# Transformer block with layer norm, causal attention, expert router and LoRA

A Trainium2 kernel in raw Bass, and a series of changes to it. Each change is traced through the code, then its result is given.

For each of two batches, q and k are projected, split into three bf16 parts, written to DRAM and loaded back as stacked 96-row operands for eight groups of four heads, with three stack copies in rotation. Score "units" go from `pe` through a ring of three PSUM banks to `dve`, which takes row maxima one group ahead, the first `EARLY` units two groups ahead. The maxima enter the transposed score matmuls as two extra rows against rows of -1, so `act` can exponentiate directly, `pool` masks the diagonal blocks, and `pe` multiplies by v with a ones column that gives the softmax denominator. Semaphores order every hand-over: `s_filled` and `s_emptied` count ring items, `s_pair` and `s_pair_free` count pairs of score banks. The output projection, second norm, router and expert stage follow the group loop.

## The inputs

The reference program's inputs, by name, type and shape:

~~~text
L0_attn_x: float32 [2, 1024, 512]
L0_attn_Wq: float32 [512, 512]
L0_attn_bq: float32 [512]
L0_attn_Wk: float32 [512, 512]
L0_attn_bk: float32 [512]
L0_attn_Wv: float32 [512, 512]
L0_attn_bv: float32 [512]
L0_attn_Wo: float32 [512, 512]
L0_attn_bo: float32 [512]
L0_ffn_router_w: float32 [8, 512]
L0_ffn_router_b: float32 [8]
L0_ffn_A: float32 [8, 16, 512]
L0_ffn_Bm: float32 [8, 512, 16]
~~~

## The kernel

This version passes the check below. Parts that the changes do not touch are left out, as marked.

~~~python
from contextlib import ExitStack
import concourse.bass as bass
from concourse import mybir
ALU = mybir.AluOpType
ACT = mybir.ActivationFunctionType
AX = mybir.AxisListType
F32 = mybir.dt.float32
BF16 = mybir.dt.bfloat16
P = 128
BATCH, L, D = 2, 1024, 512
H, HD = 32, 16
E, R, TOP = 8, 16, 2
ER = E * R
LORA_SCALE = 8.0 / R
EPS = 1e-5
Q_SCALE = HD ** -0.5
TT = L // P
KC = D // P
HG = 4
NG = H // HG
CH = 512
NCH = L // CH
TPC = CH // P
SLOT = P // HG
NEG = -1e30
LOW = -3e38
PARTS = 3
Q_PART = (0, 0, 0, 1, 1, 2)
K_PART = (0, 1, 2, 0, 1, 0)
TERMS = HD * len(Q_PART)
MROWS = 2
STEPS = [(c, kb, CH - P * max(0, kb - TPC * c)) for c in range(NCH) for kb in range(TPC * (c + 1))]
NS = len(STEPS)
DIAG = [kb >= TPC * c for c, kb, _ in STEPS]
ND = sum(DIAG)
LAST = [max(s for s in range(NS) if STEPS[s][0] == c) for c in range(NCH)]
UNITS = []
for _i in (0, 7, 1, 6, 2, 5, 3, 4):
    for _j in range(HG):
        for _c in range(_i // TPC):
            UNITS.append((_i, _j, _c * CH, CH, False))
        UNITS.append((_i, _j, (_i // TPC) * CH, P * (_i % TPC + 1), True))
NU = len(UNITS)
DIAG_UNITS = [v for v in range(NU) if UNITS[v][4]]
PV_LAG = 2
NSPLIT = 2 * KC * NCH
STACK_DMAS = 2 * len(Q_PART)
BODY = 3
LOOPS = (NG - 2) // BODY
UNIT_STEPS = 9
EARLY = 9
def cut(units, steps):
    step_cost = [STEPS[s][2] + P for s in steps]
    unit_cost = [UNITS[v][3] + P for v in units]
    dealt, v = {}, 0
    for x, s in enumerate(steps):
        start = v
        while v < len(units) and sum(unit_cost[:v + 1]) * sum(step_cost) <= sum(unit_cost) * sum(step_cost[:x + 1]):
            v += 1
        dealt[s] = units[start:v]
    assert v == len(units)
    return dealt
DEALT = {**cut(range(EARLY, NU), range(UNIT_STEPS)), **cut(range(EARLY), range(UNIT_STEPS, NS))}
def units_of(s):
    return [("unit" if s < UNIT_STEPS else "early", v) for v in DEALT[s]]
LAST_UNIT_STEP = UNIT_STEPS - 1
OT_PREV_STEP, OT_STEP, MT_STEP = PV_LAG, LAST[0] + PV_LAG + 1, LAST_UNIT_STEP + 1
RING = 3
MT_PLACE = 2
def step_items(s):
    items = units_of(s)
    return items[:MT_PLACE] + ["max rows"] + items[MT_PLACE:] if s == MT_STEP else items
RING_ITEMS = [x for s in range(NS) for x in step_items(s)]
HEAD_ITEMS = NU + 1 + EARLY
GROUP_ITEMS = len(RING_ITEMS)
RING_ROW = HEAD_ITEMS + (NG - 1) * GROUP_ITEMS
assert GROUP_ITEMS * BODY % RING == 0
def ring_base(g):
    return HEAD_ITEMS + g * GROUP_ITEMS
def ring_slot(r, at):
    return (HEAD_ITEMS + r * GROUP_ITEMS + at) % RING
def pair_items(first):
    items = []
    for s in range(NS):
        items += [("scores", s, 0), ("scores", s, 1)]
        if s == OT_PREV_STEP and not first:
            items.append("out of the group before")
        if s == OT_STEP:
            items.append("out")
    return items
PAIR_GROUP = 2 * NS + NCH
PAIR_ROW = NG * PAIR_GROUP
assert PAIR_GROUP % 2 == 0
def pair_base(g, first):
    return 0 if first else g * PAIR_GROUP - 1
def pair_slot(k, first):
    return (pair_base(1, first) + k) % 2
def unit_places(first):
    if first:
        places = {v: v - EARLY for v in range(EARLY)}
    else:
        places = {v: RING_ITEMS.index(("early", v)) - GROUP_ITEMS for v in range(EARLY)}
    places.update({x[1]: k for k, x in enumerate(RING_ITEMS) if x[0] == "unit"})
    return places
ROUTER_OPS = 22
RT_EXP = 3
PB = 3
XR = 4
JUNK = 2
PROJ_BANK, PROJ_BANKS = 2, 4
ST_BANK = 2
NPROJ = NSPLIT + TT
LAPS = [len(range(r, NG, BODY)) for r in range(BODY)]
POOL_CONSTS = 10
VEC_CONSTS = 3 + E
FIRST_MAX, LAST_MAX = NSPLIT // KC + 5, NPROJ - 4
def head_items(u):
    if FIRST_MAX <= u <= LAST_MAX:
        n, k = LAST_MAX + 1 - FIRST_MAX, u - FIRST_MAX
        return [("unit", v) for v in range(NU * k // n, NU * (k + 1) // n)]
    if u == LAST_MAX + 1:
        return ["max rows"]
    n, k = NPROJ - 2 - LAST_MAX, u - LAST_MAX - 2
    return [("early", v) for v in range(EARLY * k // n, EARLY * (k + 1) // n)] if k >= 0 else []
def split_unit(u):
    return u // (2 * NCH), u % 2, u // 2 % NCH
def tiles_before(u):
    if u == 0:
        return range(0, TPC)
    return range(TPC + 2 * (u - 1), TPC + 2 * u) if u <= 2 else range(0)
def block_kernel(nc, x, wq, bq, wk, bk, wv, bv, wo, bo, rw, rb, la, lb, out):
    parts = nc.dram_tensor("qk_parts", [BATCH, 2, PARTS, D, L], BF16).ap()
    with ExitStack() as ctx:
        def sb(name, shape, dt=F32):
            return ctx.enter_context(nc.sbuf_tensor(name, shape, dt))
        def sem(name):
            return ctx.enter_context(nc.semaphore(name))
        ident = sb("ident", [P, P])
        ident_b = sb("ident_b", [P, P], BF16)
        strip = sb("strip", [P, CH])
        w_sb = {n: sb(f"w{n}_sb", [P, KC, D]) for n in "qkvo"}
        la_sb = sb("la_sb", [P, KC, ER + E])
# ... lines 143 to 145 left out
        bv_row = sb("bv_row", [P, D])
        bo_row = sb("bo_row", [P, D])
        rb_row = sb("rb_row", [P, E])
        rank = sb("rank", [P, TT, E])
        x_in = sb("x_in", [P, XR, D])
        ln_stat = sb("ln_stat", [P, 2, 6])
        ln_mv = sb("ln_mv", [P, 2, 2])
        ln_var = sb("ln_var", [P, 2])
        ln_rstd = sb("ln_rstd", [P, 2])
        minus_half = sb("minus_half", [P, 1])
        xh = sb("xh", [P, 2, D])
        xhT = sb("xhT", [P, KC, L])
        att = xhT[:, :, :].rearrange("p a b -> p (a b)").rearrange("p (t d) -> p t d", t=TT)
        qf = sb("qf", [P, 2, CH])
        rest = sb("rest", [P, 2, CH])
        split = sb("split", [P, 2, PARTS, CH], BF16)
        v_sb = sb("v_sb", [P, TT, D])
        x2 = v_sb
        vg = sb("vg", [P, BODY, TT, HG, SLOT])
        qs = sb("qs", [P, BODY, HG, L], BF16)
        ks = sb("ks", [P, BODY, HG, L], BF16)
        mx = sb("mx", [P, BODY, NCH, HG * TT])
        mf = sb("mf", [P, HG * TT])
        mb = sb("mb", [P, P], BF16)
        mt = sb("mt", [P, P], BF16)
        junk = sb("junk", [P, JUNK, CH], BF16)
        pt = sb("pt", [P, PB, HG, CH])
        oT = sb("oT", [P, NCH, CH])
        rden = sb("rden", [P, NCH, HG * TPC])
        minus_one = sb("minus_one", [P, TPC])
        turned = sb("turned", [P, NCH, CH])
        attT = sb("attT", [P, 2, KC, P])
        x2T = att[:, :, :].rearrange("p t (k c) -> p t k c", k=KC)
        pt_flat = pt[:, :, :, :].rearrange("p a b c -> p (a b c)")
        hw = pt_flat[:, 0:TT * ER].rearrange("p (t n) -> p t n", t=TT)
        hwT = sb("hwT", [P, 2, TPC, P])
        rt = sb("rt", [P, 7, TT, E])
        rs = sb("rs", [P, 8, TT])
        banks = ctx.enter_context(nc.psum_tensor("banks", [P, 8, CH], F32))
        O_BANK = 6
        LOGIT_BANK, H_BANK = 6, 2
        RING_BANKS = (0, 1, 7)
        s_w = {n: sem(f"w_{n}_loaded") for n in "qkvo"}
# ... lines 189 to 191 left out
        s_parts = [sem(f"parts_written{k}") for k in range(4)]
        s_stack = [sem(f"stack_loaded{i}") for i in range(BODY)]
        s_mrow = sem("max_rows_loaded")
        s_y = sem("y_stored")
        s_pool = sem("pool_consts")
        s_vec = sem("vector_consts")
        s_bias = sem("biases_loaded")
        s_bias_q = sem("bias_scaled")
# ... lines 200 to 215 left out
        s_neg = sem("minus_one_rows_copied")
        s_mf = sem("row_max")
        s_m1 = sem("row_max_part1")
        s_mb = sem("row_max_parts")
# ... lines 220 to 241 left out
        SMALL = 16 * 6
        def group_loop(eng, b, group):
            group(b * NG, 0, 0, True, False)
            with eng.Fori(0, LOOPS) as k:
                for q in range(BODY):
                    g = k * BODY + (1 + q)
                    group(b * NG + g, g, (1 + q) % BODY, False, False)
            group(b * NG + (NG - 1), NG - 1, (NG - 1) % BODY, False, True)
        block = ctx.enter_context(nc.Block())
        @block.sync
        def _(sp):
            with sp.Fori(0, BATCH) as b:
                parts_b = parts[bass.ds(b, 1)]
                x_b = x[bass.ds(b, 1)]
                for i in range(TT):
                    if i >= XR:
                        sp.wait_ge(s_xh, b * (2 * TT) + (i - XR + 1))
                    sp.dma_start(x_in[:, i % XR, :], x_b[0, i * P:(i + 1) * P, :]).then_inc(s_x[i % XR], 16)
                def store_parts(u):
                    t, w, c = split_unit(u)
                    sp.wait_ge(s_q1, b * NSPLIT + u + 1)
                    sp.wait_ge(s_q3, b * NSPLIT + u + 1)
                    dst = parts_b[0, w, :, t * P:(t + 1) * P, c * CH:(c + 1) * CH].rearrange("s d l -> d s l")
                    sp.dma_start(dst, split[:, u % 2, :, :]).then_inc(s_parts[u % 4], 16)
                def load_block(g, r, k):
                    w, n = k // len(Q_PART), k % len(Q_PART)
                    dst, part = ((qs, Q_PART[n]), (ks, K_PART[n]))[w]
                    src = parts_b[0, w, part, bass.ds(g * (HG * HD), HG * HD), :]
                    sp.dma_start(dst[n * HD:(n + 1) * HD, r, :, :],
                                 src.rearrange("(j d) l -> d j l", j=HG)).then_inc(s_stack[r], 16)
                def load_stack(g, r):
                    for k in range(STACK_DMAS):
                        load_block(g, r, k)
                def load_max_rows(g, r):
                    k = ring_base(g - 1) + RING_ITEMS.index("max rows") if g else NU
                    sp.wait_ge(s_emptied, b * RING_ROW + (k + 1))
                    for m in range(MROWS):
                        sp.dma_start(qs[TERMS + m:TERMS + m + 1, r, :, :].rearrange("p j l -> p (j l)"),
                                     mt[m * HG * TT:(m + 1) * HG * TT, :]).then_inc(s_mrow, 16)
                per_unit = 4
                blocks = [(g, k) for g in range(BODY) for k in range(STACK_DMAS)]
                for u in range(NSPLIT):
                    store_parts(u)
                    if u < NSPLIT // KC:
                        continue
                    for g, k in blocks[(u - NSPLIT // KC) * per_unit:(u - NSPLIT // KC + 1) * per_unit]:
                        if k == 0:
                            t = g * KC // NG
                            for q in range(4):
                                sp.wait_ge(s_parts[q], b * (16 * NSPLIT // 4) + 16 * (t + 1))
                            sp.nop(nofuse=True)
                        load_block(g, g, k)
                for k in range(4):
                    sp.wait_ge(s_parts[k], b * (16 * NSPLIT // 4) + 16 * KC)
                sp.nop(nofuse=True)
                load_max_rows(0, 0)
                for g in range(NG - BODY):
                    load_max_rows(g + 1, (g + 1) % BODY)
                    sp.wait_ge(s_pair, b * PAIR_ROW + pair_base(g + 1, False))
                    load_stack(g + BODY, g % BODY)
                for g in range(NG - BODY + 1, NG):
                    load_max_rows(g, g % BODY)
                for i in range(TT):
                    if i >= XR:
                        sp.wait_ge(s_x2, b * TT + (i - XR + 1))
                    sp.dma_start(x_in[:, i % XR, :], x_b[0, i * P:(i + 1) * P, :]).then_inc(s_x[i % XR], 16)
                sp.wait_ge(s_x2, b * TT + TT)
                sp.nop(nofuse=True)
            sp.wait_ge(s_y, BATCH * TT * 16 + 1)
        @block.gpsimd
        def _(pool):
# ... lines 313 to 324 left out
            pool.memset(vg[:, :, :, :, HD:HD + 1], 1.0).then_inc(s_pool, 1)
            pool.wait_ge(s_pool, POOL_CONSTS)
            pool.wait_ge(s_vec, VEC_CONSTS)
            for i in range(BODY):
                first = 1 if i == 0 else 0
# ... lines 330 to 332 left out
            with pool.Fori(0, BATCH) as b:
                def copy_v(n, g, r):
                    pool.tensor_copy(vg[:, r, :, :, 0:HD],
                                     v_sb[:, :, bass.ds(g * (HG * HD), HG * HD)].rearrange("p t (j d) -> p t j d", j=HG)
                                     ).then_inc(s_vg, 1)
                def inverse_deviation(m):
                    pool.wait_ge(s_var, b * (2 * TT) + (m + 1))
                    pool.tensor_tensor(out=ln_rstd[:, m % 2:m % 2 + 1], in0=ln_var[:, m % 2:m % 2 + 1],
                                       in1=minus_half[:, :], op=ALU.pow).then_inc(s_rstd, 1)
# ... lines 342 to 346 left out
                def normalise(n, g, c, k):
                    pool.wait_ge(s_pair_free, b * PAIR_ROW + k + 1)
                    src = turned[:, c, :].rearrange("p (t j s) -> p t j s", t=TPC, j=HG)
                    inverse = rden[:, c, :].rearrange("p (t j) -> p t j", t=TPC)
                    pool.tensor_tensor(out=inverse, in0=src[:, :, :, HD],
                                       in1=minus_one[:, :].unsqueeze(2).to_broadcast([P, TPC, HG]),
                                       op=ALU.pow).then_inc(s_rd, 1)
                    pool.wait_ge(s_rd, n * NCH + (c + 1))
                    dst = att[:, c * TPC:(c + 1) * TPC, bass.ds(g * (HG * HD), HG * HD)]
                    pool.tensor_tensor(out=dst.rearrange("p t (j d) -> p t j d", j=HG), in0=src[:, :, :, 0:HD],
                                       in1=inverse.unsqueeze(3).to_broadcast([P, TPC, HG, HD]),
                                       op=ALU.mult).then_inc(s_on, 1)
                def group(n, g, r, first, last):
                    items, base = pair_items(first), pair_base(g, first)
                    for s in range(NS):
                        if s == OT_PREV_STEP + 1 and not first:
                            normalise(n - 1, g - 1, 1, base + items.index("out of the group before"))
                        if s == OT_STEP + 1:
                            normalise(n, g, 0, base + items.index("out"))
                        if DIAG[s]:
                            pool.wait_ge(s_pair_free, b * PAIR_ROW + base + items.index(("scores", s, 1)) + 1)
                            pool.nop(nofuse=True)
                            blk = pt[:, s % PB, :, 0:P]
                            pool.affine_select(out=blk, in_=blk, compare_op=ALU.is_ge, fill=0.0, base=0,
                                               pattern=[[0, HG], [1, P]], channel_multiplier=-1).then_inc(s_mask, 1)
                        if s == LAST[0] + 1 and not last:
                            copy_v(n + 1, g + 1, (r + 1) % BODY)
                group_loop(pool, b, group)
                normalise(b * NG + (NG - 1), NG - 1, 1, PAIR_ROW - 1)
                for i in range(TT):
                    pool.wait_ge(s_x[i % XR], b * (16 * 2 * TT // XR) + 16 * (TT // XR + i // XR + 1))
# ... lines 378 to 384 left out
        def _(act):
            def load_weight(n, w):
                act.dma_start(w_sb[n][:, :, :], w.rearrange("(k p) n -> p k n", p=P)).then_inc(s_w[n], 16)
# ... lines 388 to 404 left out
            with act.Fori(0, BATCH) as b:
                def copy_transposed(i):
                    act.wait_ge(s_xT, b * (2 * TT) + (i + 1))
                    act.activation(xhT[:, :, i * P:(i + 1) * P], banks[:, i % 2, :].rearrange("p (k c) -> p k c", k=KC),
                                   ACT.Copy).then_inc(s_xTc, 1)
# ... lines 410 to 428 left out
                def copy_out(n, c):
                    act.wait_ge(s_pv, n * NS + (LAST[c] + 1))
                    act.activation(oT[:, c, :], banks[:, O_BANK, :], ACT.Copy).then_inc(s_ot, 1)
                def copy_turned(n, c, k, slot):
                    act.wait_ge(s_pair, b * PAIR_ROW + k + 1)
                    act.activation(turned[:, c, :], banks[:, ST_BANK + 2 * slot, :], ACT.Copy).then_inc(s_pair_free, 1)
                def group(n, g, r, first, last):
                    items, base = pair_items(first), pair_base(g, first)
                    for s, (c, kb, w) in enumerate(STEPS):
                        for hp in range(2):
                            k = items.index(("scores", s, hp))
                            bank = ST_BANK + 2 * pair_slot(k, first)
                            act.wait_ge(s_pair, b * PAIR_ROW + base + k + 1)
                            if not (first and s < PB):
                                act.wait_ge(s_pv, n * NS + (s - PB + 1))
                            act.activation(pt[:, s % PB, 2 * hp:2 * hp + 2, 0:w],
                                           banks[:, bank:bank + 2, 0:w], ACT.Exp).then_inc(s_pair_free, 1)
                            if hp == 0 and s == PV_LAG - 1 and not first:
                                copy_out(n - 1, 1)
                            if hp == 0 and s == LAST[0] + PV_LAG:
                                copy_out(n, 0)
                        if s == OT_PREV_STEP and not first:
                            k = items.index("out of the group before")
                            act.wait_ge(s_on, n * NCH - 1)
                            copy_turned(n - 1, 1, base + k, pair_slot(k, first))
                        if s == OT_STEP:
                            k = items.index("out")
                            if not first:
                                act.wait_ge(s_on, n * NCH - 1)
                            copy_turned(n, 0, base + k, pair_slot(k, first))
                group_loop(act, b, group)
                copy_out(b * NG + (NG - 1), 1)
                act.wait_ge(s_on, b * (NG * NCH) + (NG * NCH - 2))
                copy_turned(b * NG + (NG - 1), 1, PAIR_ROW - 1, (PAIR_ROW - 1) % 2)
                for i in range(TT + 3):
                    if i < TT:
                        act.wait_ge(s_aT, b * TT + (i + 1))
                        if i >= 2:
                            act.wait_ge(s_wo, b * TT + (i - 1))
                        act.activation(attT[:, i % 2, :, :], banks[:, i % 2, :].rearrange("p (k c) -> p k c", k=KC),
                                       ACT.Copy).then_inc(s_aTc, 1)
                    if 0 <= i - 3 < TT:
                        a = i - 3
                        act.wait_ge(s_xT, b * (2 * TT) + (TT + a + 1))
                        act.activation(x2T[:, a, :, :], banks[:, 4 + a % 2, :].rearrange("p (k c) -> p k c", k=KC),
                                       ACT.Copy).then_inc(s_xTc, 1)
                act.wait_ge(s_rt, b * ROUTER_OPS + RT_EXP)
                act.activation(rt[:, 2, :, :], rt[:, 1, :, :], ACT.Exp).then_inc(s_re, 1)
                for q in range(TT // TPC):
                    act.wait_ge(s_hT, b * (TT // TPC) + (q + 1))
                    act.activation(hwT[:, q, :, :], banks[:, q, :].rearrange("p (t c) -> p t c", t=TPC),
                                   ACT.Copy).then_inc(s_hTc, 1)
                out_b = out[bass.ds(b, 1)]
                for i in range(TT):
                    act.wait_ge(s_out, b * TT + (i + 1))
                    act.dma_start(out_b[0, i * P:(i + 1) * P, :], x2[:, i, :]).then_inc(s_y, 16)
        @block.vector
        def _(dve):
            dve.memset(mx[:, :, :, :], LOW).then_inc(s_vec, 1)
            dve.memset(mb[:, :], 0.0).then_inc(s_vec, 1)
            dve.memset(ks[TERMS:TERMS + MROWS, 0, 0, :], -1.0).then_inc(s_vec, 1)
            for e in range(E):
                dve.memset(rank[:, :, e:e + 1], float(E - e)).then_inc(s_vec, 1)
            dve.nop(nofuse=True).then_inc(s_y, 1)
            dve.wait_ge(s_vec, VEC_CONSTS)
            dve.wait_ge(s_pool, POOL_CONSTS)
            with dve.Fori(0, BATCH) as b:
                def moments(src, m):
                    k = m % 2
                    dve.bn_stats(ln_stat[:, k, :], src).then_inc(s_stat, 1)
                    dve.wait_ge(s_stat, b * (2 * TT) + (m + 1))
                    dve.nop(nofuse=True)
                    dve.bn_aggr(ln_mv[:, k, :], ln_stat[:, k, :]).then_inc(s_aggr, 1)
                    dve.wait_ge(s_aggr, b * (2 * TT) + (m + 1))
                    dve.tensor_scalar(ln_var[:, k:k + 1], ln_mv[:, k, 1:2], EPS, None, ALU.add).then_inc(s_var, 1)
                def normed(src, i, m):
                    k = m % 2
                    dve.wait_ge(s_rstd, b * (2 * TT) + (m + 1))
                    if i >= 2:
                        dve.wait_ge(s_xT, b * (2 * TT) + (m - 1))
                    dve.tensor_scalar(xh[:, k, :], src, ln_mv[:, k, 0:1], ln_rstd[:, k:k + 1],
                                      ALU.subtract, ALU.mult).then_inc(s_xh, 1)
                for i in range(TT + 1):
                    if i < TT:
                        dve.wait_ge(s_x[i % XR], b * (16 * 2 * TT // XR) + 16 * (i // XR + 1))
                        moments(x_in[:, i % XR, :], i)
                    if i:
                        normed(x_in[:, (i - 1) % XR, :], i - 1, i - 1)
                def filled(k):
                    dve.wait_ge(s_filled, b * RING_ROW + k + 1)
                def unit_max(rr, v, base, at, slot):
                    i, j, k0, w, diag = UNITS[v]
                    dst = mx[:, rr, k0 // CH, j * TT + i:j * TT + i + 1]
                    bank = banks[:, RING_BANKS[slot(at[v])], :]
                    filled(base + at[v])
                    if diag:
                        m = DIAG_UNITS.index(v)
                        if m >= JUNK:
                            dve.wait_ge(s_emptied, b * RING_ROW + base + (at[DIAG_UNITS[m - JUNK]] + 1))
                        dve.nop(nofuse=True)
                        dve.tensor_tensor_reduce(junk[:, m % JUNK, 0:w], bank[:, 0:w], strip[:, CH - w:CH],
                                                 1.0, LOW, ALU.add, ALU.max, dst).then_inc(s_emptied, 1)
                    else:
                        dve.tensor_reduce(dst, bank, AX.X, ALU.max).then_inc(s_emptied, 1)
                def max_parts(n, rr, base, at):
                    def row_max():
                        dve.wait_ge(s_emptied, b * RING_ROW + base + (at[NU - 1] + 1))
                        dve.tensor_tensor(out=mf[:, :], in0=mx[:, rr, 0, :], in1=mx[:, rr, 1, :], op=ALU.max).then_inc(s_mf, 1)
                    def part_1():
                        dve.wait_ge(s_mf, n + 1)
                        dve.tensor_copy(mb[:, 0:HG * TT], mf[:, :]).then_inc(s_m1, 1)
                    def part_2():
                        dve.wait_ge(s_m1, n + 1)
                        dve.tensor_tensor(out=mb[:, HG * TT:2 * HG * TT], in0=mf[:, :], in1=mb[:, 0:HG * TT],
                                          op=ALU.subtract).then_inc(s_mb, 1)
                    return [row_max, part_1, part_2]
                def copy_max_rows(k, slot):
                    filled(k)
                    dve.tensor_copy(mt[0:MROWS * HG * TT, :],
                                    banks[0:MROWS * HG * TT, RING_BANKS[slot], :].bitcast(BF16)[:, 0:P]).then_inc(s_emptied, 1)
                def split_rest(u):
                    k = u % 2
                    def rest_1():
                        dve.wait_ge(s_qf, b * NSPLIT + (u + 1))
                        dve.wait_ge(s_q1, b * NSPLIT + (u + 1))
                        dve.tensor_tensor(out=rest[:, k, :], in0=qf[:, k, :], in1=split[:, k, 0, :],
                                          op=ALU.subtract).then_inc(s_r1, 1)
                    def part_2():
                        dve.wait_ge(s_r1, b * NSPLIT + (u + 1))
                        dve.tensor_copy(split[:, k, 1, :], rest[:, k, :]).then_inc(s_q2, 1)
                    def part_3():
                        dve.wait_ge(s_q2, b * NSPLIT + (u + 1))
                        dve.tensor_tensor(out=split[:, k, 2, :], in0=rest[:, k, :], in1=split[:, k, 1, :],
                                          op=ALU.subtract).then_inc(s_q3, 1)
                    return [rest_1, part_2, part_3]
                def copy_v(i):
                    def add_bias():
                        if i == 0:
                            dve.wait_ge(s_small, SMALL)
                            dve.wait_ge(s_y, b * (TT * 16) + 1)
                        dve.wait_ge(s_proj, b * NPROJ + (NSPLIT + i + 1))
                        dve.tensor_tensor(out=v_sb[:, i, :], in0=banks[:, PROJ_BANK + (NSPLIT + i) % PROJ_BANKS, :],
                                          in1=bv_row[:, :], op=ALU.add).then_inc(s_v, 1)
                    return [add_bias]
                own = {v: v for v in range(NU)}
                for u in range(NPROJ + 1):
                    jobs = []
                    if 0 <= u - 1 < NSPLIT:
                        jobs = split_rest(u - 1)
                    elif u - 1 >= NSPLIT:
                        jobs = copy_v(u - 1 - NSPLIT)
                    items = head_items(u) if u < NPROJ else []
                    for k in range(max(len(jobs), len(items))):
                        if k < len(jobs):
                            jobs[k]()
                        if k >= len(items):
                            continue
                        if items[k] == "max rows":
                            copy_max_rows(NU, NU % RING)
                        elif items[k][0] == "unit":
                            unit_max(0, items[k][1], 0, own, lambda at: at % RING)
                            if items[k][1] == NU - 1:
                                for operation in max_parts(b * NG, 0, 0, own):
                                    operation()
                        else:
                            unit_max(1, items[k][1], NU + 1, own, lambda at: (NU + 1 + at) % RING)
                def group(n, g, r, first, last):
                    if last:
                        return
                    base, places = ring_base(g), unit_places(first)
                    early = {x[1]: k for k, x in enumerate(RING_ITEMS) if x[0] == "early"}
                    def slot(k):
                        return ring_slot(r, k)
                    left = []
                    for k, x in enumerate(RING_ITEMS):
                        if x[0] == "unit":
                            unit_max((r + 1) % BODY, x[1], base, places, slot)
                            if x[1] == NU - 1:
                                left = max_parts(n + 1, (r + 1) % BODY, base, places)
                                left.pop(0)()
                        elif x[0] == "early":
                            unit_max((r + 2) % BODY, x[1], base, early, slot)
                            if left:
                                left.pop(0)()
                        else:
                            assert not left
                            copy_max_rows(base + k, slot(k))
                group_loop(dve, b, group)
                for i in range(TT + 1):
                    if i < TT:
                        dve.wait_ge(s_wo, b * TT + (i + 1))
                        dve.wait_ge(s_xb, b * TT + (i + 1))
                        dve.tensor_tensor(out=x2[:, i, :], in0=banks[:, 2 + i % 2, :], in1=x_in[:, i % XR, :],
                                          op=ALU.add).then_inc(s_x2, 1)
                        dve.wait_ge(s_x2, b * TT + (i + 1))
                        moments(x2[:, i, :], TT + i)
                    if i:
                        normed(x2[:, i - 1, :], i - 1, TT + i - 1)
                steps = [0]
                def link(ins):
                    steps[0] += 1
                    ins.then_inc(s_rt, 1)
                    dve.wait_ge(s_rt, b * ROUTER_OPS + steps[0])
                def over_experts(x):
                    return x.unsqueeze(2).to_broadcast([P, TT, E])
                def each(out, a, b_, op):
                    link(dve.tensor_tensor(out=out, in0=a, in1=b_, op=op))
                def row(n):
                    return rs[:, n, :]
# ... lines 638 to 640 left out
                each(logits, banks[:, LOGIT_BANK, 0:TT * E].rearrange("p (t e) -> p t e", t=TT), rb_row[:, :].unsqueeze(1).to_broadcast([P, TT, E]), ALU.add)
                link(dve.tensor_reduce(big, logits, AX.X, ALU.max))
                each(shifted, logits, over_experts(big), ALU.subtract)
                assert steps[0] == RT_EXP
# ... lines 645 to 648 left out
                def take_best(src, best, mark, hot):
                    link(dve.tensor_reduce(best, src, AX.X, ALU.max))
                    each(tmp, src, over_experts(best), ALU.is_equal)
                    each(tmp, tmp, rank[:, :, :], ALU.mult)
                    link(dve.tensor_reduce(mark, tmp, AX.X, ALU.max))
                    each(hot, tmp, over_experts(mark), ALU.is_equal)
                take_best(probs, p1, f1, first_hot)
# ... lines 656 to 675 left out
        def _(pe):
            pe.wait_ge(s_pool, POOL_CONSTS)
            with pe.Fori(0, BATCH) as b:
                def transpose_tile(bank, src, s):
                    for k in range(KC):
                        m = pe.transpose(banks[:, bank, k * P:(k + 1) * P], src[:, k * P:(k + 1) * P], ident[:, :])
                    m.then_inc(s, 1)
                def transpose_normed(i):
                    pe.wait_ge(s_xh, b * (2 * TT) + (i + 1))
                    if i >= 2:
                        pe.wait_ge(s_xTc, b * (2 * TT) + (i - 1))
                    transpose_tile(i % 2, xh[:, i % 2, :], s_xT)
                def bank_free(u):
                    v = u - PROJ_BANKS
                    if v >= NSPLIT:
                        pe.wait_ge(s_v, b * TT + (v - NSPLIT + 1))
                    elif v >= 0:
                        pe.wait_ge(s_q1, b * NSPLIT + (v + 1))
                def project(u, between):
# ... lines 695 to 709 left out
                    for k in range(KC):
                        if u < NSPLIT:
                            m = pe.matmul(bank, w_sb[n][:, k, t * P:(t + 1) * P], xhT[:, k, c * CH:(c + 1) * CH],
                                          start=(k == 0), stop=(k == KC - 1))
                        else:
# ... lines 715 to 719 left out
                        for x in between[len(between) * k // KC:len(between) * (k + 1) // KC]:
                            if x == "max rows":
                                turn_max(b * NG, NU, NU % RING)
                            elif x[0] == "unit":
                                unit_scores(0, x[1], x[1], x[1] % RING, x[1] < RING)
                            else:
                                unit_scores(1, x[1], NU + 1 + x[1], (NU + 1 + x[1]) % RING)
                def emptied(k):
                    pe.wait_ge(s_emptied, b * RING_ROW + k - (RING - 1))
                def unit_scores(r, v, k, slot, fresh=False):
                    i, j, k0, w, diag = UNITS[v]
                    if not fresh:
                        emptied(k)
                    pe.matmul(banks[:, RING_BANKS[slot], 0:w], qs[0:TERMS, r, j, i * P:(i + 1) * P],
                              ks[0:TERMS, r, j, k0:k0 + w], start=True, stop=True).then_inc(s_filled, 1)
                def pair_free(k):
                    pe.wait_ge(s_pair_free, b * PAIR_ROW + k - 1)
                def scores_T(r, s, hp, g, first):
                    c, kb, w = STEPS[s]
                    k = pair_items(first).index(("scores", s, hp))
                    bank = ST_BANK + 2 * pair_slot(k, first)
                    if first and k == 1:
                        pe.wait_ge(s_v, b * TT + TT)
                    if not (first and k < 2):
                        pair_free(pair_base(g, first) + k)
                    for j in range(2 * hp, 2 * hp + 2):
                        m = pe.matmul(banks[:, bank + j % 2, 0:w], ks[0:TERMS + MROWS, r, j, kb * P:(kb + 1) * P],
                                      qs[0:TERMS + MROWS, r, j, (c + 1) * CH - w:(c + 1) * CH], start=True, stop=True)
                    m.then_inc(s_pair, 1)
                def pv(n, r, s, exps, first):
# ... lines 750 to 753 left out
                    if s == 0:
                        pe.wait_ge(s_vg, n + 1)
                        if not first:
                            pe.wait_ge(s_ot, n * NCH)
                    if s == LAST[0] + 1:
                        pe.wait_ge(s_ot, n * NCH + 1)
                    for j in range(HG):
                        m = pe.matmul(banks[j * SLOT:(j + 1) * SLOT, O_BANK, CH - w:CH], vg[:, r, kb, j, :],
                                      pt[:, s % PB, j, 0:w], start=(kb == 0), stop=(s == LAST[c]))
                    m.then_inc(s_pv, 1)
                def exps_before(s):
                    before = pair_items(False)
                    return before.index(("scores", s, 1)) + 1 - len(before)
                def turn_out(n, c, k, slot):
                    pe.wait_ge(s_ot, n * NCH + (c + 1))
                    pair_free(k)
                    for t in range(TPC):
                        m = pe.transpose(banks[:, ST_BANK + 2 * slot, t * P:(t + 1) * P], oT[:, c, t * P:(t + 1) * P],
                                         ident[:, :])
                    m.then_inc(s_pair, 1)
                def turn_max(n, k, slot):
                    pe.wait_ge(s_mb, n + 1)
                    emptied(k)
                    pe.transpose(banks[:, RING_BANKS[slot], :].bitcast(BF16)[:, 0:P], mb[:, :],
                                 ident_b[:, :]).then_inc(s_filled, 1)
                def stack_ready(g, r):
                    q = (r + 2) % BODY
                    fill = 16 * STACK_DMAS
                    if r == 0 and LAPS[q] == 2:
                        fills = fill if isinstance(g, int) else 2 * fill
                    else:
                        fills = g * (fill // BODY) + (2 - q + BODY) * (fill // BODY)
                    pe.wait_ge(s_stack[q], b * (fill * LAPS[q]) + fills)
# ... lines 787 to 792 left out
                pe.wait_ge(s_v, b * TT + (TT - 2))
                pe.wait_ge(s_neg, 16 * BODY)
                def group(n, g, r, first, last):
                    pe.wait_ge(s_mrow, n * (16 * MROWS) + 16 * MROWS)
                    pairs, base = pair_items(first), pair_base(g, first)
                    for s in range(NS):
                        items = [] if last else step_items(s)
                        cuts = [len(items) * x // 4 for x in range(5)]
                        def some_items(a, z):
                            for x in items[cuts[a]:cuts[z]]:
                                k = RING_ITEMS.index(x)
                                if x == "max rows":
                                    turn_max(n + 1, ring_base(g) + k, ring_slot(r, k))
                                else:
                                    ahead = 1 if x[0] == "unit" else 2
                                    unit_scores((r + ahead) % BODY, x[1], ring_base(g) + k, ring_slot(r, k))
                        scores_T(r, s, 0, g, first)
                        if s == UNIT_STEPS and not last:
                            stack_ready(g, r)
                        some_items(0, 1)
                        if s >= PV_LAG:
                            pv(n, r, s - PV_LAG, base + pairs.index(("scores", s - PV_LAG, 1)) + 1, first)
                        elif not first:
                            t = NS + s - PV_LAG
                            pv(n - 1, (r - 1) % BODY, t, base + exps_before(t), False)
                        some_items(1, 2)
                        scores_T(r, s, 1, g, first)
                        some_items(2, 4)
                        if s == OT_PREV_STEP and not first:
                            k = pairs.index("out of the group before")
                            turn_out(n - 1, 1, base + k, pair_slot(k, first))
                        if s == OT_STEP:
                            k = pairs.index("out")
                            turn_out(n, 0, base + k, pair_slot(k, first))
# ... lines 827 to 831 left out
                for i in range(TT + 4):
                    if i < TT:
                        if i >= 2:
                            pe.wait_ge(s_aTc, b * TT + (i - 1))
                        if i == 0:
                            pe.wait_ge(s_emptied, b * RING_ROW + RING_ROW)
                            pe.wait_ge(s_on, b * (NG * NCH) + (NG * NCH - 1))
                        if i == TPC:
                            pe.wait_ge(s_on, b * (NG * NCH) + NG * NCH)
                        transpose_tile(i % 2, att[:, i, :], s_aT)
                        if i == 1:
# ... lines 843 to 884 left out
def kernel(**inputs):
# ... lines 886 to 902 left out
    for name, a in data.items():
        a = _np.ascontiguousarray(a)
        arrays[f"in_{name}"] = a
        args.append(nc.dram_tensor(f"in_{name}", a.shape, _mybir.dt.from_np(a.dtype), kind="ExternalInput").ap())
    args.append(nc.dram_tensor("out_x", f["L0_attn_x"].shape, F32, kind="ExternalOutput").ap())
# ... lines 908 to 911 left out
~~~

## The check

Each version is built for the chip and then run in the instruction-level simulator with its race detector on. The run must end, and the outputs must be finite and agree with the reference within bounds. A version can fail by a data race (a PSUM bank conflict among them), a semaphore race, a deadlock, NaN or inf, wrong values, a read of memory that it has not written, or a refusal by the build. The simulator fills memory that was never written with NaN and refuses most reads of bytes that still belong to an earlier tile.

## Change 1, to the kernel above

This one passes the check and is taken as given; a later change starts from it.

~~~diff
--- before.py
+++ after.py
@@ -484,7 +484,7 @@
                     act.dma_start(out_b[0, i * P:(i + 1) * P, :], x2[:, i, :]).then_inc(s_y, 16)
         @block.vector
         def _(dve):
-            dve.memset(mx[:, :, :, :], LOW).then_inc(s_vec, 1)
+            dve.memset(mx[:, :, :], LOW).then_inc(s_vec, 1)
             dve.memset(mb[:, :], 0.0).then_inc(s_vec, 1)
             dve.memset(ks[TERMS:TERMS + MROWS, 0, 0, :], -1.0).then_inc(s_vec, 1)
             for e in range(E):
~~~

## Change 2, to the kernel above

~~~diff
--- before.py
+++ after.py
@@ -48,7 +48,7 @@
 BODY = 3
 LOOPS = (NG - 2) // BODY
 UNIT_STEPS = 9
-EARLY = 9
+EARLY = 11
 def cut(units, steps):
     step_cost = [STEPS[s][2] + P for s in steps]
     unit_cost = [UNITS[v][3] + P for v in units]
@@ -66,7 +66,7 @@
 LAST_UNIT_STEP = UNIT_STEPS - 1
 OT_PREV_STEP, OT_STEP, MT_STEP = PV_LAG, LAST[0] + PV_LAG + 1, LAST_UNIT_STEP + 1
 RING = 3
-MT_PLACE = 2
+MT_PLACE = 3
 def step_items(s):
     items = units_of(s)
     return items[:MT_PLACE] + ["max rows"] + items[MT_PLACE:] if s == MT_STEP else items
~~~

The change raises `EARLY` from 9 to 11, so two more units are taken two groups ahead, and moves "max rows" one place later through `MT_PLACE`. Two things are to be checked: whether `part_1` and `part_2` are both issued before anything that waits on `turn_max`, and whether `pe` and `dve` agree on each item's ring slot and its `s_filled` and `s_emptied` counts.

Steps 9, 10 and 11 cost 512, 384 and 256, so `cut` deals the eleven early units as 0 to 5, 6 to 8, and 9 and 10. Step 9 becomes early 0, 1, 2, "max rows", early 3, 4, 5. On `dve`, unit 47 leaves `part_1` and `part_2` in `left`. Early 0 issues the first and early 1 the second, so `assert not left` holds. `turn_max` waits for `s_mb`, which `part_2` raises, and for the bank of early 0, three items earlier. `dve` issues both before `copy_max_rows` waits for `turn_max`, so no circle forms.

`HEAD_ITEMS` is 48 + 1 + 11 = 60, `GROUP_ITEMS` is 37 + 1 + 11 = 49, and 49 × 3 divides by `RING`. Both engines walk `RING_ITEMS` with `ring_base` and `ring_slot`. The head's early units sit at 49 to 59, and `unit_places` reaches them as `v - EARLY` from base 60. Each batch fills and empties 60 + 7 × 49 = 403 items, which is `RING_ROW`, so counts and slots agree in both batches.

Verdict: it passes the check.

Result: the version passed the check.

## Change 3, on top of change 1

~~~diff
--- before.py
+++ after.py
@@ -164,7 +164,7 @@
         vg = sb("vg", [P, BODY, TT, HG, SLOT])
         qs = sb("qs", [P, BODY, HG, L], BF16)
         ks = sb("ks", [P, BODY, HG, L], BF16)
-        mx = sb("mx", [P, BODY, NCH, HG * TT])
+        mx = sb("mx", [P, NCH, HG * TT])
         mf = sb("mf", [P, HG * TT])
         mb = sb("mb", [P, P], BF16)
         mt = sb("mt", [P, P], BF16)
@@ -516,9 +516,9 @@
                         normed(x_in[:, (i - 1) % XR, :], i - 1, i - 1)
                 def filled(k):
                     dve.wait_ge(s_filled, b * RING_ROW + k + 1)
-                def unit_max(rr, v, base, at, slot):
+                def unit_max(v, base, at, slot):
                     i, j, k0, w, diag = UNITS[v]
-                    dst = mx[:, rr, k0 // CH, j * TT + i:j * TT + i + 1]
+                    dst = mx[:, k0 // CH, j * TT + i:j * TT + i + 1]
                     bank = banks[:, RING_BANKS[slot(at[v])], :]
                     filled(base + at[v])
                     if diag:
@@ -530,10 +530,10 @@
                                                  1.0, LOW, ALU.add, ALU.max, dst).then_inc(s_emptied, 1)
                     else:
                         dve.tensor_reduce(dst, bank, AX.X, ALU.max).then_inc(s_emptied, 1)
-                def max_parts(n, rr, base, at):
+                def max_parts(n, base, at):
                     def row_max():
                         dve.wait_ge(s_emptied, b * RING_ROW + base + (at[NU - 1] + 1))
-                        dve.tensor_tensor(out=mf[:, :], in0=mx[:, rr, 0, :], in1=mx[:, rr, 1, :], op=ALU.max).then_inc(s_mf, 1)
+                        dve.tensor_tensor(out=mf[:, :], in0=mx[:, 0, :], in1=mx[:, 1, :], op=ALU.max).then_inc(s_mf, 1)
                     def part_1():
                         dve.wait_ge(s_mf, n + 1)
                         dve.tensor_copy(mb[:, 0:HG * TT], mf[:, :]).then_inc(s_m1, 1)
@@ -586,12 +586,12 @@
                         if items[k] == "max rows":
                             copy_max_rows(NU, NU % RING)
                         elif items[k][0] == "unit":
-                            unit_max(0, items[k][1], 0, own, lambda at: at % RING)
+                            unit_max(items[k][1], 0, own, lambda at: at % RING)
                             if items[k][1] == NU - 1:
-                                for operation in max_parts(b * NG, 0, 0, own):
+                                for operation in max_parts(b * NG, 0, own):
                                     operation()
                         else:
-                            unit_max(1, items[k][1], NU + 1, own, lambda at: (NU + 1 + at) % RING)
+                            unit_max(items[k][1], NU + 1, own, lambda at: (NU + 1 + at) % RING)
                 def group(n, g, r, first, last):
                     if last:
                         return
@@ -602,12 +602,12 @@
                     left = []
                     for k, x in enumerate(RING_ITEMS):
                         if x[0] == "unit":
-                            unit_max((r + 1) % BODY, x[1], base, places, slot)
+                            unit_max(x[1], base, places, slot)
                             if x[1] == NU - 1:
-                                left = max_parts(n + 1, (r + 1) % BODY, base, places)
+                                left = max_parts(n + 1, base, places)
                                 left.pop(0)()
                         elif x[0] == "early":
-                            unit_max((r + 2) % BODY, x[1], base, early, slot)
+                            unit_max(x[1], base, early, slot)
                             if left:
                                 left.pop(0)()
                         else:
~~~

The change drops the `BODY` dimension from `mx`, so all groups share one buffer of row maxima, and removes the copy index `rr` from `unit_max` and `max_parts`. Two things are to be checked: whether every early `unit_max` write to `mx` comes after the preceding group's `row_max` read, and whether each early maximum stays in `mx` until its own group's `row_max`.

`row_max` reads every column of `mx[:, 0, :]` and `mx[:, 1, :]`. In `group`, `left.pop(0)()` issues it right after unit 47, item 38 of `RING_ITEMS`. Item 39 is `("early", 0)`. `UNITS[0]` is tile 0, head 0, so its `dst` is column 0 of chunk 0, which `row_max` reads. That `unit_max` waits on `filled`, and the matmul behind the count waited on `s_emptied` only as far as item 36, unit 45. Its `m` is 0, below `JUNK`, so no `s_emptied` wait is issued. `s_mf`, raised by `row_max`, is first waited on in `part_1`, issued after this `unit_max`.

The Trainium skill's VectorE page says that an operation which is not held can start before the earlier one has finished, so queue order does not order this write after the read. Group 0 meets it first, because the head issues `part_1` before its early units.

The 48 units name 48 distinct columns, so units 9 to 47 overwrite no early maximum, and the second place holds. The unordered write to `mx` is a data race.

Verdict: it fails with a data race.

Result: the version failed with a data race.

~~~text
RaceCondition: Single-core race (core 0)
WRITE(mx) without proper synchronization with prior op READ(mx) which is DVE instruction #264, but this WRITE is only synchronized with DVE instructions through #263.
Prior Instruction I-3200 : DVE TensorTensor wait:S[ring_bank_emptied]>=R[DVE_tmp_3193] out=[dt.float32@mf_set:[[32, 128], [1, 32]]] in=[dt.float32@mx_set:[[64, 128], [1, 32]], dt.float32@mx_set+32:[[64, 128], [1, 32]]] op=AluOpType.max  update:S[row_max]++1
[cut]
~~~

## Change 4, to the kernel above

~~~diff
--- before.py
+++ after.py
@@ -111,7 +111,7 @@
 ST_BANK = 2
 NPROJ = NSPLIT + TT
 LAPS = [len(range(r, NG, BODY)) for r in range(BODY)]
-POOL_CONSTS = 10
+POOL_CONSTS = 9
 VEC_CONSTS = 3 + E
 FIRST_MAX, LAST_MAX = NSPLIT // KC + 5, NPROJ - 4
 def head_items(u):
~~~

The change lowers `POOL_CONSTS`, the count of `s_pool` that `pool`, `dve` and `pe` wait for at the start, from 10 to 9. Two things are to be checked: whether a count of 9 on `s_pool` implies that every constant incrementing it has been written, and whether each reader of `vg`'s ones column is ordered after the `memset` that fills it.

The last instruction before `pool.wait_ge(s_pool, POOL_CONSTS)` is `pool.memset(vg[:, :, :, :, HD:HD + 1], 1.0).then_inc(s_pool, 1)`. The Trainium skill's GPSIMD page says that a core starts its share of the next instruction after finishing its share of the one before, and that an instruction completes when all eight cores are done. Pool's increments therefore arrive in program order. Nine of the ten counted increments leave out the last, so the count does not imply that this `memset` is finished. `pool`, `dve` and `pe` can pass their waits while the ones column is still being written.

That column is read by `pe` in `pv`, as `vg[:, r, kb, j, :]`. At step 0 of each group `pv` executes `pe.wait_ge(s_vg, n + 1)` before its matmuls. `s_vg` is raised by Pool's `copy_v`, which stands after the `memset` in program order. A core that has finished `copy_v` has finished its share of the `memset`, so `s_vg` at 1 means the ones have landed. `copy_v` itself writes columns 0 to 15 and leaves column 16 alone.

Verdict: it passes the check.

Result: the version passed the check.
